# A change to a kernel

A Trainium2 kernel in Tile for eight cores. Each change is traced through the code before it is run; then its result is given, and at the end why.

## The inputs

From the reference program:

~~~python
kernel_name = 'mk_macaron_d1_jaxref_r8_359144'
~~~

The reference program's inputs, by name, type and shape, before any split over the cores:

~~~text
L0_attn_x: bfloat16 [2, 1024, 128]
L0_attn_Wq: bfloat16 [16, 128, 64]
L0_attn_Wk: bfloat16 [16, 128, 64]
L0_attn_Wv: bfloat16 [16, 128, 64]
L0_attn_Wo: bfloat16 [1024, 128]
L0_attn_gamma: bfloat16 [128]
L0_attn_beta: bfloat16 [128]
L0_ffn_shared_w1: bfloat16 [512, 128]
L0_ffn_shared_b1: bfloat16 [512]
L0_ffn_shared_w2: bfloat16 [128, 512]
L0_ffn_shared_b2: bfloat16 [128]
L0_ffn_router_w: bfloat16 [8, 128]
L0_ffn_router_b: bfloat16 [8]
L0_ffn_spec_w1: bfloat16 [8, 512, 128]
L0_ffn_spec_b1: bfloat16 [8, 512]
L0_ffn_spec_w2: bfloat16 [8, 128, 512]
L0_ffn_spec_b2: bfloat16 [8, 128]
~~~

## The kernel

This version passes the check below.

~~~python
from contextlib import ExitStack
from concourse import mybir, bass
F32 = mybir.dt.float32
BF = mybir.dt.bfloat16
U32 = mybir.dt.uint32
AF = mybir.ActivationFunctionType
OP = mybir.AluOpType
ENG = mybir.EngineType
GROUPS = [list(range(8))]
ALL = ("core_a", "core_b", "hbm")
def input_shard_spec():
    return {
        "L0_attn_x": (None, ALL, None),
        "L0_attn_Wq": (ALL, None, None),
        "L0_attn_Wk": (ALL, None, None),
        "L0_attn_Wv": (ALL, None, None),
        "L0_attn_Wo": (ALL, None),
    }
def kernel(tc, ins, outs):
    nc = tc.nc
    PS = bass.MemoryType.PSUM
    with (
        tc.tile_pool(name="const", bufs=1) as cp,
        tc.tile_pool(name="hbuf", bufs=4) as hp,
        tc.tile_pool(name="pbuf", bufs=4) as pp,
        tc.tile_pool(name="ps", bufs=2, space=PS) as ps_s,
        tc.tile_pool(name="pw", bufs=2, space=PS) as ps_w,
        tc.tile_pool(name="po", bufs=2, space=PS) as ps_o,
        tc.manual_schedule(engines={ENG.PE, ENG.Activation, ENG.DVE, ENG.Pool, ENG.SP}),
    ):
        Kernel(nc, tc, ins, outs, cp, hp, pp, ps_s, ps_w, ps_o).run()
class Kernel:
    def __init__(self, nc, tc, ins, outs, cp, hp, pp, ps_s, ps_w, ps_o):
        self.nc, self.tc, self.ins, self.out = nc, tc, ins, outs[0]
        self.cp, self.hp, self.pp, self.ps_s, self.ps_w, self.ps_o = cp, hp, pp, ps_s, ps_w, ps_o
        self.uid = 0
    def T(self, shape, dt, name):
        self.uid += 1
        return self.cp.tile(shape, dt, name=f"{name}_{self.uid}")
    def loads(self):
        nc, ins, T = self.nc, self.ins, self.T
        self.x0 = T([128, 2, 128], BF, "x0")
        nc.scalar.dma_start(out=self.x0[:], in_=ins["L0_attn_x"].rearrange("b p d -> p b d"))
        w1_s, w2_s = ins["L0_ffn_shared_w1"], ins["L0_ffn_shared_w2"]
        w1_e, w2_e = ins["L0_ffn_spec_w1"], ins["L0_ffn_spec_w2"]
        self.w1raw, self.w2 = [None] * 9, [None] * 9
        def tr1(lo, hi):
            t = T([128, (hi - lo) * 512], BF, "w1T")
            src = w1_s[:, :] if lo == 0 else w1_e[lo - 1 : hi - 1].rearrange("e f d -> (e f) d")
            nc.sync.dma_start_transpose(out=t[:], in_=src)
            for e in range(lo, hi):
                self.w1raw[e] = t[:, (e - lo) * 512 : (e - lo + 1) * 512]
        def tr2(lo, hi):
            t = T([128, 4, (hi - lo) * 128], BF, "w2T")
            src = w2_s[:, :] if lo == 0 else w2_e[lo - 1 : hi - 1].rearrange("e d f -> (e d) f")
            nc.sync.dma_start_transpose(out=t[:], in_=src)
            for e in range(lo, hi):
                self.w2[e] = t[:, :, (e - lo) * 128 : (e - lo + 1) * 128]
        self.w1p = T([128, 9, 512], BF, "w1p")
        self.rw = T([8, 128], BF, "rw")
        self.rb = T([8, 1], BF, "rb")
        self.zero = T([128, 512], BF, "zero")
        nc.vector.memset(self.zero[:], 0.0)
        self.b2 = T([128, 128], BF, "b2")
        nc.vector.memset(self.b2[:], 0.0)
        tr1(0, 1)
        nc.scalar.dma_start(out=self.rw[:], in_=ins["L0_ffn_router_w"][:, :])
        nc.scalar.dma_start(out=self.rb[:], in_=ins["L0_ffn_router_b"].rearrange("(e o) -> e o", o=1))
        tr2(0, 1)
        nc.gpsimd.dma_start(out=self.w1p[127:128, 0, :], in_=ins["L0_ffn_shared_b1"].rearrange("(o f) -> o f", o=1))
        nc.gpsimd.dma_start(out=self.w1p[127:128, 1:9, :], in_=ins["L0_ffn_spec_b1"].rearrange("(o e) f -> o e f", o=1))
        nc.gpsimd.dma_start(out=self.b2[0:8, :], in_=ins["L0_ffn_spec_b2"][:, :])
        nc.gpsimd.dma_start(out=self.b2[8:9, :], in_=ins["L0_ffn_shared_b2"].rearrange("(o d) -> o d", o=1))
        for lo, hi in ((1, 3), (3, 6), (6, 9)):
            tr1(lo, hi)
            tr2(lo, hi)
        self.wq, self.wk, self.wv = (T([128, 2, 64], BF, n) for n in ("wq", "wk", "wv"))
        self.wo = T([128, 128], BF, "wo")
        nc.sync.dma_start(out=self.wq[:], in_=ins["L0_attn_Wq"].rearrange("h d e -> d h e"))
        nc.sync.dma_start(out=self.wk[:], in_=ins["L0_attn_Wk"].rearrange("h d e -> d h e"))
        nc.sync.dma_start(out=self.wv[:], in_=ins["L0_attn_Wv"].rearrange("h d e -> d h e"))
        nc.sync.dma_start(out=self.wo[:], in_=ins["L0_attn_Wo"][:, :])
        self.gam, self.bet = T([128, 128], BF, "gam"), T([128, 128], BF, "bet")
        nc.sync.dma_start(out=self.gam[:], in_=ins["L0_attn_gamma"].rearrange("(o d) -> o d", o=1).to_broadcast([128, 128]))
        nc.sync.dma_start(out=self.bet[:], in_=ins["L0_attn_beta"].rearrange("(o d) -> o d", o=1).to_broadcast([128, 128]))
    def consts(self):
        nc, T = self.nc, self.T
        self.ident = T([128, 128], BF, "ident")
        nc.vector.memset(self.ident[:], 0.0)
        self.amat = T([128, 128], BF, "amat")
        nc.vector.memset(self.amat[:], 0.0)
        self.mhalf = T([128, 2], F32, "mhalf")
        nc.vector.memset(self.mhalf[:], -0.5)
        self.vaug = [T([128, 8, 2, 65], BF, f"vaug{b}") for b in range(2)]
        self.xnb = [T([128, 128], BF, f"xnb{b}") for b in range(2)]
        self.combp = [T([128, 128], BF, f"combp{b}") for b in range(2)]
        for b in range(2):
            nc.vector.memset(self.xnb[b][:, 127:128], 1.0)
            nc.vector.memset(self.combp[b][:], 0.0)
            nc.vector.memset(self.combp[b][:, 8:9], 1.0)
        i = self.ident[:]
        a = self.amat[:]
        nc.gpsimd.affine_select(out=a, in_=a, pattern=[[0, 128]], compare_op=OP.not_equal, fill=-1.0, base=-127, channel_multiplier=1)
        nc.gpsimd.affine_select(out=a, in_=a, pattern=[[-1, 128]], compare_op=OP.not_equal, fill=1.0, base=0, channel_multiplier=1)
        nc.gpsimd.affine_select(out=i, in_=i, pattern=[[-1, 128]], compare_op=OP.not_equal, fill=1.0, base=0, channel_multiplier=1)
        self.iota8 = T([128, 2, 2, 8], F32, "iota8")
        nc.gpsimd.iota(self.iota8[:], pattern=[[0, 4], [1, 8]], base=0, channel_multiplier=0, allow_small_or_imprecise_dtypes=True)
        for b in range(2):
            nc.gpsimd.memset(self.vaug[b][:, :, :, 64:65], 1.0)
        warm = T([128, 1], F32, "warm")
        nc.scalar.activation(warm[:], self.mhalf[:, 0:1], AF.Gelu_apprx_tanh)
    def router(self):
        nc, T = self.nc, self.T
        rwf, r127 = T([8, 128], F32, "rwf"), T([8, 1], F32, "r127")
        nc.vector.tensor_copy(r127[:], self.rw[:, 127:128])
        nc.vector.tensor_scalar(rwf[:], self.rw[:], r127[:], None, op0=OP.subtract)
        nc.vector.tensor_copy(rwf[:, 127:128], self.rb[:])
        rhl = T([8, 2, 128], BF, "rhl")
        nc.vector.tensor_copy(rhl[:, 0, :], rwf[:])
        nc.vector.tensor_tensor(rhl[:, 1, :], rwf[:], rhl[:, 0, :], op=OP.subtract)
        self.rhl = rhl
    def router_T(self):
        nc, T, rhl = self.nc, self.T, self.rhl
        prt = self.ps_w.tile([128, 2, 8], BF, name="prt", tag="w")
        for k in range(2):
            nc.tensor.transpose(prt[:, k, :], rhl[:, k, :], self.ident[0:8, 0:8])
        self.rT = T([128, 2, 8], BF, "rT")
        nc.vector.tensor_copy(self.rT[:], prt[:])
        nc.vector.tensor_scalar_mul(self.b2[0:8, :], self.b2[0:8, :], 2.0)
    def rstd(self, srcs, eps):
        nc, T = self.nc, self.T
        n = len(srcs)
        mv = T([128, n, 2], F32, "mv")
        for i, s in enumerate(srcs):
            st = T([128, 6], F32, "st")
            nc.vector.bn_stats(st[:], s)
            nc.vector.bn_aggr(mv[:, i, :], st[:])
        rs = T([128, n], F32, "rs")
        ve = T([128, n], F32, "ve")
        nc.vector.tensor_scalar_add(ve[:], mv[:, :, 1], eps)
        nc.gpsimd.tensor_tensor(rs[:], ve[:], self.mhalf[:, 0:n], op=OP.pow)
        return [(mv[:, i, 0:1], rs[:, i : i + 1]) for i in range(n)]
    def normal(self, out, src, m):
        self.nc.vector.tensor_scalar(out, src, m[0], m[1], op0=OP.subtract, op1=OP.mult)
    def transposed(self, src, out):
        pt = self.ps_w.tile([128, 128], BF, name="pt", tag="w")
        self.nc.tensor.transpose(pt[:], src, self.ident[:])
        self.nc.vector.tensor_copy(out, pt[:])
    def logits(self, xnT, n):
        nc, T = self.nc, self.T
        pl = self.ps_w.tile([128, n, 8], F32, name="pl", tag="w")
        m8, ix = T([128, n, 8], F32, "m8"), T([128, n, 8], U32, "ix")
        for i in range(n):
            for k in range(2):
                nc.tensor.matmul(pl[:, i, :], lhsT=xnT[:, i * 128 : (i + 1) * 128], rhs=self.rT[:, k, :], start=(k == 0), stop=(k == 1))
        lg = T([128, n, 8], F32, "lg")
        nc.vector.tensor_copy(lg[:], pl[:])
        for i in range(n):
            nc.vector.max(m8[:, i, :], lg[:, i, :])
            nc.vector.max_index(ix[:, i, :], m8[:, i, :], lg[:, i, :])
        ixf, df = T([128, n, 2], F32, "ixf"), T([128, n], F32, "df")
        nc.vector.tensor_tensor(df[:], m8[:, :, 0], m8[:, :, 1], op=OP.subtract)
        nc.vector.tensor_copy(ixf[:], ix[:, :, 0:2])
        eq = T([128, n, 2, 8], F32, "eq")
        wide = ixf[:].rearrange("p n (k o) -> p n k o", o=1).to_broadcast([128, n, 2, 8])
        nc.vector.tensor_tensor(eq[:], self.iota8[:, 0:n], wide, op=OP.is_equal)
        return df, eq
    def gate_weights(self, df, eq, n, halves, by_exp):
        nc, T = self.nc, self.T
        th, gw = T([128, n], F32, "th"), T([128, n, 2], F32, "gw")
        if by_exp:
            e1 = T([128, n], F32, "e1")
            nc.scalar.activation(th[:], df[:], AF.Exp, scale=-1.0)
            nc.vector.tensor_scalar(e1[:], th[:], 2.0, 2.0, op0=OP.mult, op1=OP.add)
            nc.vector.reciprocal(gw[:, :, 0], e1[:])
            nc.vector.tensor_tensor(gw[:, :, 1], gw[:, :, 0], th[:], op=OP.mult)
        else:
            nc.scalar.activation(th[:], df[:], AF.Tanh, scale=0.5)
            nc.vector.tensor_scalar(gw[:, :, 0], th[:], 0.25, 0.25, op0=OP.mult, op1=OP.add)
            nc.vector.tensor_scalar(gw[:, :, 1], th[:], -0.25, 0.25, op0=OP.mult, op1=OP.add)
        comb = T([128, n, 8], F32, "comb")
        cTs = {}
        wide = gw[:].rearrange("p n (k o) -> p n k o", o=1).to_broadcast([128, n, 2, 8])
        nc.vector.tensor_tensor(eq[:], eq[:], wide, op=OP.mult)
        nc.vector.tensor_tensor(comb[:], eq[:, :, 0, :], eq[:, :, 1, :], op=OP.add)
        for i, b in enumerate(halves):
            nc.gpsimd.tensor_copy(self.combp[b][:, 0:8], comb[:, i, :])
        return {b: comb[:, i, :] for i, b in enumerate(halves)}
    def gate_transposes(self, halves):
        nc = self.nc
        out = {}
        for b in halves:
            cT = self.T([128, 128], BF, "cT")
            self.transposed(self.combp[b][:], cT[:])
            out[b] = cT
        return out
    def warm(self, n):
        if n:
            pz = self.ps_s.tile([128, 512], F32, name="pz", tag="s")
            for _ in range(n):
                self.nc.tensor.matmul(pz[:], lhsT=self.zero[:, 0:128], rhs=self.zero[:], start=True, stop=True)
    def prep(self, e, on_act):
        nc = self.nc
        pw = self.ps_w.tile([128, 512], F32, name="pw", tag="w")
        nc.tensor.matmul(pw[:], lhsT=self.amat[:], rhs=self.w1raw[e], start=True, stop=True)
        if on_act:
            nc.scalar.copy(self.w1p[0:127, e, :], pw[0:127, :])
        else:
            nc.vector.tensor_copy(self.w1p[0:127, e, :], pw[0:127, :])
    def up(self, es, xnT, n):
        ph = self.ps_s.tile([128, 4 * len(es), n], F32, name="ph", tag="s")
        for k, e in enumerate(es):
            for c in range(4):
                self.nc.tensor.matmul(ph[:, 4 * k + c, :], lhsT=self.w1p[:, e, c * 128 : (c + 1) * 128], rhs=xnT, start=True, stop=True)
        return ph
    def gelu(self, ph, es, n):
        hb = self.hp.tile([128, 4 * len(es), n], BF, name="hb", tag="h")
        self.nc.scalar.activation(hb[:], ph[:], AF.Gelu_apprx_tanh)
        return hb
    def down(self, hb, es, halves, cT, comb, src, acc):
        nc = self.nc
        py = self.ps_o.tile([128, len(es), len(halves), 128], F32, name="py", tag="o")
        for k, e in enumerate(es):
            for i, b in enumerate(halves):
                for c in range(4):
                    nc.tensor.matmul(py[:, k, i, :], lhsT=hb[:, 4 * k + c, i * 128 : (i + 1) * 128], rhs=self.w2[e][:, c, :], start=(c == 0), stop=(c == 3 and e > 0))
                if e == 0:
                    nc.tensor.matmul(py[:, k, i, :], lhsT=cT[b][:], rhs=self.b2[:], start=False, stop=True)
        for k, e in enumerate(es):
            for i, b in enumerate(halves):
                if e == 0:
                    nc.vector.scalar_tensor_tensor(acc[b], py[:, k, i, :], 0.5, src[b], op0=OP.mult, op1=OP.add)
                else:
                    nc.vector.scalar_tensor_tensor(acc[b], py[:, k, i, :], comb[b][:, e - 1 : e], acc[b], op0=OP.mult, op1=OP.add)
    def ffn1(self, open_collective):
        T = self.T
        both = [0, 1]
        src = {b: self.x0[:, b, :] for b in both}
        xnT = T([128, 256], BF, "xnT1")
        self.warm(8)
        self.prep(0, True)
        self.warm(4)
        ms = self.rstd([src[0], src[1]], 1e-5)
        self.prep(1, True)
        self.router()
        for b in both:
            self.normal(self.xnb[b][:, 0:127], src[b][:, 0:127], ms[b])
        self.prep(2, True)
        self.router_T()
        for b in both:
            self.transposed(self.xnb[b][:], xnT[:, b * 128 : (b + 1) * 128])
        h = {}
        up = lambda e: self.up([e], xnT[:], 256)
        p0, p1 = up(0), up(1)
        df, eq = self.logits(xnT[:], 2)
        h[0] = self.gelu(p0, [0], 256)
        comb = self.gate_weights(df, eq, 2, both, False)
        self.cc = open_collective()
        h[1] = self.gelu(p1, [1], 256)
        acc = T([128, 2, 128], F32, "x1")
        self.x1 = {b: acc[:, b, :] for b in both}
        dn = lambda es, hv, hb: self.down(hb, es, hv, cT, comb, src, self.x1)
        self.prep(3, False)
        p2 = up(2)
        h[2] = self.gelu(p2, [2], 256)
        self.prep(4, False)
        cT = self.gate_transposes(both)
        dn([0], both, h[0])
        p = up(3)
        self.prep(5, False)
        dn([1], both, h[1])
        h[3] = self.gelu(p, [3], 256)
        p = up(4)
        dn([2], both, h[2])
        h[4] = self.gelu(p, [4], 256)
        self.prep(6, True)
        p = up(5)
        self.prep(7, False)
        dn([3], both, h[3])
        h[5] = self.gelu(p, [5], 256)
        pa = self.up([6, 7], xnT[:, 0:128], 128)
        self.prep(8, False)
        dn([4], both, h[4])
        ha = self.gelu(pa, [6, 7], 128)
        pb = self.up([8], xnT[:, 0:128], 128)
        hb = self.gelu(pb, [8], 128)
        dn([5], both, h[5])
        pc = self.up([6, 7], xnT[:, 128:256], 128)
        dn([6, 7], [0], ha)
        hc = self.gelu(pc, [6, 7], 128)
        pd = self.up([8], xnT[:, 128:256], 128)
        dn([8], [0], hb)
        hd = self.gelu(pd, [8], 128)
        self.ln2(0)
        dn([6, 7], [1], hc)
        self.ln2_send(0)
        dn([8], [1], hd)
        self.ln2(1)
        self.ln2_send(1)
        for b in both:
            self.x1b[b] = T([128, 128], F32, "x1b")
            self.nc.gpsimd.tensor_tensor(self.x1b[b][:], self.x1[b], self.bet[:], op=OP.add)
    def ln2(self, b):
        (m,) = self.rstd([self.x1[b]], 1e-5)
        self.xn2[b] = self.T([128, 128], BF, "xn2")
        self.normal(self.xn2[b][:], self.x1[b], m)
    def ln2_send(self, b):
        s = self.T([128, 128], BF, "xsend")
        self.transposed(self.xn2[b][:], s[:])
        n = self.cc.remote_dma_broadcast_einops(self.xa[b][:], s[:], remote_sem=self.cc.sems[b], repeat="R p f -> S p R f")
        self.cc.wait_inc(self.cc.sems[b], n, acquire=[self.xa[b][:]])
    def qkv(self, b, half, what, on_act=False):
        nc = self.nc
        xT = self.xa[b][:].rearrange("p r t -> p (r t)")
        sl = slice(half * 512, (half + 1) * 512)
        copy = nc.scalar.copy if on_act else nc.vector.tensor_copy
        if what in "qk":
            w, dst = (self.wq, self.qT[b]) if what == "q" else (self.wk, self.kT[b])
            pq = self.ps_w.tile([128, 512], F32, name="pq", tag="w")
            nc.tensor.matmul(pq[:], lhsT=w[:].rearrange("p h e -> p (h e)"), rhs=xT[:, sl], start=True, stop=True)
            copy(dst[:, sl], pq[:])
        else:
            pv = self.ps_w.tile([128, 4, 128], F32, name="pv", tag="w")
            for i in range(4):
                t0 = half * 4 + i
                nc.tensor.matmul(pv[:, i, :], lhsT=xT[:, t0 * 128 : (t0 + 1) * 128], rhs=self.wv[:].rearrange("p h e -> p (h e)"), start=True, stop=True)
            copy(self.vaug[b][:, half * 4 : half * 4 + 4, :, 0:64], pv[:].rearrange("p i (h e) -> p i h e", h=2))
    def scores(self, b, u):
        j, t0, t1 = u
        nc = self.nc
        js = slice(j * 128, (j + 1) * 128)
        s = self.ps_s.tile([128, 2, 512], F32, name="s", tag="s")
        for i in range(t0, t1):
            for h in range(2):
                hs = slice(h * 64, (h + 1) * 64)
                k = i - t0
                nc.tensor.matmul(s[:, h, k * 128 : (k + 1) * 128], lhsT=self.kT[b][hs, i * 128 : (i + 1) * 128], rhs=self.qT[b][hs, js], start=True, stop=True)
        return s
    def probs(self, u, s):
        j, t0, t1 = u
        nc, n = self.nc, t1 - t0
        p = self.pp.tile([128, 2, n * 128], BF, name="p", tag="P")
        nc.scalar.activation(p[:], s[:, :, 0 : n * 128], AF.Exp, scale=0.125)
        if t1 == j + 1:
            d = p[:, :, (n - 1) * 128 : n * 128]
            nc.gpsimd.affine_select(out=d, in_=d, pattern=[[0, 2], [1, 128]], compare_op=OP.is_ge, fill=0.0, base=0, channel_multiplier=-1)
        return p
    def av(self, b, u, p):
        j, t0, t1 = u
        nc = self.nc
        if j % 2 == 0 and t0 == 0:
            self.o = self.ps_o.tile([128, 2, 2, 65], F32, name="o", tag="o")
        for h in range(2):
            for i in range(t0, t1):
                k = i - t0
                nc.tensor.matmul(self.o[:, j % 2, h, :], lhsT=p[:, h, k * 128 : (k + 1) * 128], rhs=self.vaug[b][:, i, h, :], start=(j % 2 == 0 and h == 0 and i == 0), stop=(j % 2 == 1 and h == 1 and i == j))
    def norm(self, b, m):
        nc, o = self.nc, self.o
        rz = self.T([128, 2, 2], F32, "rz")
        nc.vector.reciprocal(rz[:], o[:, :, :, 64])
        ob = self.T([128, 2, 2, 64], BF, "ob")
        nc.vector.tensor_tensor(ob[:], o[:, :, :, 0:64], rz[:].rearrange("p a (h o) -> p a h o", o=1).to_broadcast([128, 2, 2, 64]), op=OP.mult)
        return ob
    def turn(self, ob):
        nc = self.nc
        pt = self.ps_w.tile([128, 2, 128], BF, name="pto", tag="w")
        for k in range(2):
            nc.tensor.transpose(pt[:, k, :], ob[:, k].rearrange("p h e -> p (h e)"), self.ident[:])
        oT = self.T([128, 2, 128], BF, "oT")
        nc.vector.tensor_copy(oT[:], pt[:])
        return oT
    def project(self, b, m, oT):
        nc = self.nc
        py = self.ps_w.tile([128, 2, 128], F32, name="pyo", tag="w")
        for k in range(2):
            nc.tensor.matmul(py[:, k, :], lhsT=oT[:, k, :], rhs=self.wo[:], start=True, stop=True)
        nc.vector.tensor_copy(self.ysend[b][:, 2 * m : 2 * m + 2, :], py[:])
    def send_y(self, b):
        n = self.cc.remote_dma_broadcast_einops(self.yr[b][:], self.ysend[b][:], remote_sem=self.cc.sems[2 + b], rearrange="R P S F -> S P R F")
        self.cc.wait_inc(self.cc.sems[2 + b], n, acquire=[self.yr[b][:]])
    def attention(self, b, fillers):
        units = []
        for j in range(8):
            units += [(j, 0, j + 1)] if j < 4 else [(j, 0, 4), (j, 4, j + 1)]
        n = len(units)
        S = {0: self.scores(b, units[0])}
        P = {}
        later = []
        for i in range(n + 1):
            if i < n:
                P[i] = self.probs(units[i], S[i])
            if i + 1 < n:
                S[i + 1] = self.scores(b, units[i + 1])
            for due in [x for x in later if x[0] <= i]:
                due[1]()
                later.remove(due)
            for f in fillers.get(i, []):
                f()
            if i >= 1:
                u = units[i - 1]
                self.av(b, u, P[i - 1])
                if u[0] % 2 == 1 and u[2] == u[0] + 1:
                    self.after_pair(b, u[0] // 2, i, later)
        return later
    def after_pair(self, b, m, i, later):
        ob = self.norm(b, m)
        cell = {}
        def one():
            cell["oT"] = self.turn(ob)
        def two():
            self.project(b, m, cell["oT"])
        later += [(i + 1, one), (i + 2, two)]
    def ysum(self, b):
        nc = self.nc
        py = self.ps_w.tile([128, 128], F32, name="pys", tag="w")
        for r in range(8):
            nc.tensor.matmul(py[:], lhsT=self.ident[:], rhs=self.yr[b][:, r, :], start=(r == 0), stop=(r == 7))
        y = self.T([128, 128], F32, "y")
        nc.vector.tensor_tensor(y[:], py[:], self.xn2[b][:], op=OP.add)
        return y
    def ln3(self, b, y):
        nc, T = self.nc, self.T
        (m,) = self.rstd([y[:]], 1e-3)
        yn = T([128, 128], F32, "yn")
        nc.vector.scalar_tensor_tensor(yn[:], y[:], m[0], self.gam[:], op0=OP.subtract, op1=OP.mult)
        self.x2[b] = T([128, 128], F32, "x2")
        nc.vector.scalar_tensor_tensor(self.x2[b][:], yn[:], m[1], self.x1b[b][:], op0=OP.mult, op1=OP.add)
    def ln4(self, b):
        (m,) = self.rstd([self.x2[b][:]], 1e-5)
        self.normal(self.xnb[b][:, 0:127], self.x2[b][:, 0:127], m)
    def ln4_T(self, b):
        self.xnT2[b] = self.T([128, 128], BF, "xnT2")
        self.transposed(self.xnb[b][:], self.xnT2[b][:])
    def finish(self, b):
        nc = self.nc
        osend = self.T([128, 128], BF, "osend")
        nc.vector.tensor_copy(osend[:], self.x3[b])
        n = self.cc.remote_dma_broadcast_einops(self.orec[b][:], osend[:], remote_sem=self.cc.sems[4 + b], repeat="R p f -> S p R f")
        self.cc.wait_inc(self.cc.sems[4 + b], n, acquire=[self.orec[b][:]])
        nc.sync.dma_start(out=self.out[b].rearrange("(r p) d -> p r d", p=128), in_=self.orec[b][:])
    EXPERTS = ([0, 1], [2, 3], [4, 5], [6, 7], [8])
    def run(self):
        T, tc = self.T, self.tc
        two = lambda shape, dt, name: [T(shape, dt, name + str(b)) for b in range(2)]
        self.xn2, self.x1b, self.x2, self.xnT2, self.x3 = ({} for _ in range(5))
        self.xa, self.yr, self.orec, self.ysend = (two([128, 8, 128], BF, n) for n in ("xa", "yr", "orec", "ysend"))
        self.qT, self.kT = two([128, 1024], BF, "qT"), two([128, 1024], BF, "kT")
        self.loads()
        self.consts()
        shared = [t[:] for t in self.xa + self.yr + self.orec]
        with ExitStack() as stack:
            self.ffn1(lambda: stack.enter_context(tc.collective(replica_groups=GROUPS, shared_outs=shared, sems=6)))
            for w, act in (("q", True), ("k", False), ("v", False)):
                self.qkv(0, 0, w, act)
            Q = lambda b, half, w: (lambda: self.qkv(b, half, w))
            later = self.attention(0, {0: [Q(0, 1, "q")], 1: [Q(0, 1, "k")], 2: [Q(0, 1, "v")], 6: [Q(1, 0, "q")], 8: [Q(1, 0, "k")], 10: [Q(1, 0, "v")]})
            st = {}
            def y0():
                st["y"] = self.ysum(0)
            def l3():
                self.ln3(0, st["y"])
            def lg():
                st["de"] = self.logits(self.xnT2[0][:], 1)
            def gw():
                st["comb"] = self.gate_weights(*st["de"], 1, [0], True)
            def gT():
                st["cT"] = self.gate_transposes([0])
            ends = [f for _, f in later]
            later = self.attention(
                1,
                {
                    0: [ends[0], Q(1, 1, "q")],
                    1: [ends[1], lambda: self.send_y(0), Q(1, 1, "k")],
                    2: [Q(1, 1, "v")],
                    5: [y0, l3],
                    6: [lambda: self.ln4(0)],
                    7: [lambda: self.ln4_T(0)],
                    8: [lg],
                    9: [gw],
                    11: [gT],
                },
            )
            comb, cT = st["comb"], st["cT"]
            es = self.EXPERTS
            xs = {0: self.x2[0][:]}
            self.x3[0] = T([128, 128], F32, "x3")[:]
            up = lambda b, k: self.up(es[k], self.xnT2[b][:], 128)
            ph = {0: up(0, 0)}
            later[0][1]()
            ph[1] = up(0, 1)
            later[1][1]()
            self.send_y(1)
            hb = {}
            for k in range(5):
                hb[k] = self.gelu(ph[k], es[k], 128)
                if k >= 1:
                    if k + 1 < 5:
                        ph[k + 1] = up(0, k + 1)
                    self.down(hb[k - 1], es[k - 1], [0], cT, comb, xs, self.x3)
            y1 = self.ysum(1)
            self.down(hb[4], es[4], [0], cT, comb, xs, self.x3)
            self.warm(8)
            self.ln3(1, y1)
            self.ln4(1)
            self.finish(0)
            self.ln4_T(1)
            xs[1] = self.x2[1][:]
            self.x3[1] = T([128, 128], F32, "x3")[:]
            ph = {0: up(1, 0)}
            df, eq = self.logits(self.xnT2[1][:], 1)
            ph[1] = up(1, 1)
            hb = {0: self.gelu(ph[0], es[0], 128)}
            comb = self.gate_weights(df, eq, 1, [1], False)
            cT = self.gate_transposes([1])
            for k in range(1, 5):
                hb[k] = self.gelu(ph[k], es[k], 128)
                if k + 1 < 5:
                    ph[k + 1] = up(1, k + 1)
                self.down(hb[k - 1], es[k - 1], [1], cT, comb, xs, self.x3)
            self.down(hb[4], es[4], [1], cT, comb, xs, self.x3)
            self.finish(1)
~~~

## The check

Each version is built for the chip and then run in the instruction-level simulator with its race detector on. The run must end, and the outputs must be finite and agree with the reference within bounds. A version can fail by a data race, a semaphore race, a deadlock, NaN or inf, wrong values, a read of memory that it has not written, or a refusal by the build. The simulator fills memory that was never written with NaN and refuses most reads of bytes that still belong to an earlier tile. Tile gives a tile its slot at its first write; tiles of one tag take their slots in the order in which the code first writes them, while other ready work may be reordered; a deadlock over slots is found when the kernel is built. The race detector takes semaphore waits and drains, with what follows from them, as order. Queue order serves between TensorE's matmuls and transposes, except in the row-tile case below; on another engine it does not order a compute instruction's write after an earlier compute instruction's read, whatever the distance. It also counts as data races, when nothing orders them, two engines on one PSUM bank and 32-partition quadrant, reads included; two matmuls from different row tiles of one tiling mode into one bank and quadrant; and two Pool instructions in which different Q7 cores both read or both write the same 16 partitions, the cores being counted from each operand's start partition. A wait on an engine's compute instruction covers its earlier compute instructions. Most reads of SBUF or PSUM bytes last written under another tensor's name are refused, padding included.

## Change 1, to the kernel above

~~~diff
--- before.py
+++ after.py
@@ -21,7 +21,7 @@
     PS = bass.MemoryType.PSUM
     with (
         tc.tile_pool(name="const", bufs=1) as cp,
-        tc.tile_pool(name="hbuf", bufs=4) as hp,
+        tc.tile_pool(name="hbuf", bufs=7) as hp,
         tc.tile_pool(name="pbuf", bufs=4) as pp,
         tc.tile_pool(name="ps", bufs=2, space=PS) as ps_s,
         tc.tile_pool(name="pw", bufs=2, space=PS) as ps_w,
@@ -66,14 +66,15 @@
         tr1(0, 1)
         nc.scalar.dma_start(out=self.rw[:], in_=ins["L0_ffn_router_w"][:, :])
         nc.scalar.dma_start(out=self.rb[:], in_=ins["L0_ffn_router_b"].rearrange("(e o) -> e o", o=1))
-        tr2(0, 1)
         nc.gpsimd.dma_start(out=self.w1p[127:128, 0, :], in_=ins["L0_ffn_shared_b1"].rearrange("(o f) -> o f", o=1))
         nc.gpsimd.dma_start(out=self.w1p[127:128, 1:9, :], in_=ins["L0_ffn_spec_b1"].rearrange("(o e) f -> o e f", o=1))
         nc.gpsimd.dma_start(out=self.b2[0:8, :], in_=ins["L0_ffn_spec_b2"][:, :])
         nc.gpsimd.dma_start(out=self.b2[8:9, :], in_=ins["L0_ffn_shared_b2"].rearrange("(o d) -> o d", o=1))
-        for lo, hi in ((1, 3), (3, 6), (6, 9)):
-            tr1(lo, hi)
-            tr2(lo, hi)
+        tr1(1, 5)
+        tr1(5, 9)
+        tr2(0, 1)
+        tr2(1, 5)
+        tr2(5, 9)
         self.wq, self.wk, self.wv = (T([128, 2, 64], BF, n) for n in ("wq", "wk", "wv"))
         self.wo = T([128, 128], BF, "wo")
         nc.sync.dma_start(out=self.wq[:], in_=ins["L0_attn_Wq"].rearrange("h d e -> d h e"))
@@ -233,73 +234,78 @@
                 else:
                     nc.vector.scalar_tensor_tensor(acc[b], py[:, k, i, :], comb[b][:, e - 1 : e], acc[b], op0=OP.mult, op1=OP.add)
     def ffn1(self, open_collective):
-        T = self.T
-        both = [0, 1]
-        src = {b: self.x0[:, b, :] for b in both}
-        xnT = T([128, 256], BF, "xnT1")
+        T, es = self.T, self.EXPERTS
+        src = {b: self.x0[:, b, :] for b in range(2)}
+        xnT = [T([128, 128], BF, "xnT1") for _ in range(2)]
+        up = lambda b, k: self.up(es[k], xnT[b][:], 128)
         self.warm(8)
         self.prep(0, True)
-        self.warm(4)
-        ms = self.rstd([src[0], src[1]], 1e-5)
-        self.prep(1, True)
-        self.router()
-        for b in both:
-            self.normal(self.xnb[b][:, 0:127], src[b][:, 0:127], ms[b])
-        self.prep(2, True)
+        self.warm(2)
+        for b in range(2):
+            (m,) = self.rstd([src[b]], 1e-5)
+            if b == 0:
+                self.router()
+            self.normal(self.xnb[b][:, 0:127], src[b][:, 0:127], m)
+            if b == 0:
+                self.transposed(self.xnb[b][:], xnT[b][:])
+                self.prep(1, True)
+        ph = {0: up(0, 0)}
+        self.prep(2, False)
+        self.prep(3, True)
+        h = {(0, 0): self.gelu(ph[0], es[0], 128)}
+        self.transposed(self.xnb[1][:], xnT[1][:])
+        ph[1] = up(0, 1)
         self.router_T()
-        for b in both:
-            self.transposed(self.xnb[b][:], xnT[:, b * 128 : (b + 1) * 128])
-        h = {}
-        up = lambda e: self.up([e], xnT[:], 256)
-        p0, p1 = up(0), up(1)
-        df, eq = self.logits(xnT[:], 2)
-        h[0] = self.gelu(p0, [0], 256)
-        comb = self.gate_weights(df, eq, 2, both, False)
+        self.prep(4, False)
+        self.prep(5, True)
+        h[0, 1] = self.gelu(ph[1], es[1], 128)
+        de = self.logits(xnT[0][:], 1)
+        ph[2] = up(0, 2)
+        self.prep(6, False)
+        self.prep(7, True)
+        h[0, 2] = self.gelu(ph[2], es[2], 128)
+        comb = self.gate_weights(*de, 1, [0], False)
+        ph[3] = up(0, 3)
+        self.prep(8, False)
+        h[0, 3] = self.gelu(ph[3], es[3], 128)
+        cT = self.gate_transposes([0])
+        de = self.logits(xnT[1][:], 1)
+        ph[4] = up(0, 4)
+        h[0, 4] = self.gelu(ph[4], es[4], 128)
+        comb.update(self.gate_weights(*de, 1, [1], False))
         self.cc = open_collective()
-        h[1] = self.gelu(p1, [1], 256)
         acc = T([128, 2, 128], F32, "x1")
-        self.x1 = {b: acc[:, b, :] for b in both}
-        dn = lambda es, hv, hb: self.down(hb, es, hv, cT, comb, src, self.x1)
-        self.prep(3, False)
-        p2 = up(2)
-        h[2] = self.gelu(p2, [2], 256)
-        self.prep(4, False)
-        cT = self.gate_transposes(both)
-        dn([0], both, h[0])
-        p = up(3)
-        self.prep(5, False)
-        dn([1], both, h[1])
-        h[3] = self.gelu(p, [3], 256)
-        p = up(4)
-        dn([2], both, h[2])
-        h[4] = self.gelu(p, [4], 256)
-        self.prep(6, True)
-        p = up(5)
-        self.prep(7, False)
-        dn([3], both, h[3])
-        h[5] = self.gelu(p, [5], 256)
-        pa = self.up([6, 7], xnT[:, 0:128], 128)
-        self.prep(8, False)
-        dn([4], both, h[4])
-        ha = self.gelu(pa, [6, 7], 128)
-        pb = self.up([8], xnT[:, 0:128], 128)
-        hb = self.gelu(pb, [8], 128)
-        dn([5], both, h[5])
-        pc = self.up([6, 7], xnT[:, 128:256], 128)
-        dn([6, 7], [0], ha)
-        hc = self.gelu(pc, [6, 7], 128)
-        pd = self.up([8], xnT[:, 128:256], 128)
-        dn([8], [0], hb)
-        hd = self.gelu(pd, [8], 128)
+        self.x1 = {b: acc[:, b, :] for b in range(2)}
+        dn = lambda b, k: self.down(h[b, k], es[k], [b], cT, comb, src, self.x1)
+        for k in range(5):
+            p = up(1, k)
+            if k == 1:
+                cT.update(self.gate_transposes([1]))
+            dn(0, k)
+            h[1, k] = self.gelu(p, es[k], 128)
         self.ln2(0)
-        dn([6, 7], [1], hc)
+        self.fold()
+        dn(1, 0)
+        dn(1, 1)
         self.ln2_send(0)
-        dn([8], [1], hd)
+        for k in (2, 3, 4):
+            dn(1, k)
         self.ln2(1)
-        self.ln2_send(1)
-        for b in both:
-            self.x1b[b] = T([128, 128], F32, "x1b")
-            self.nc.gpsimd.tensor_tensor(self.x1b[b][:], self.x1[b], self.bet[:], op=OP.add)
+    def fold(self):
+        nc = self.nc
+        qT, kT = self.T([128, 2, 128], BF, "wqT"), self.T([128, 128], BF, "wkT")
+        nc.gpsimd.memset(qT[:], 0.0)
+        pt = self.ps_w.tile([128, 128], BF, name="pt", tag="w")
+        nc.tensor.transpose(pt[:], self.wq[:].rearrange("p h e -> p (h e)"), self.ident[:])
+        for h in range(2):
+            hs = slice(h * 64, (h + 1) * 64)
+            nc.vector.tensor_copy(qT[hs, h, :], pt[hs, :])
+        self.transposed(self.wk[:].rearrange("p h e -> p (h e)"), kT[:])
+        pm = self.ps_w.tile([128, 2, 128], F32, name="pm", tag="w")
+        for h in range(2):
+            nc.tensor.matmul(pm[:, h, :], lhsT=qT[:, h, :], rhs=kT[:], start=True, stop=True)
+        self.wm = self.T([128, 2, 128], BF, "wm")
+        nc.vector.tensor_copy(self.wm[:], pm[:])
     def ln2(self, b):
         (m,) = self.rstd([self.x1[b]], 1e-5)
         self.xn2[b] = self.T([128, 128], BF, "xn2")
@@ -314,11 +320,10 @@
         xT = self.xa[b][:].rearrange("p r t -> p (r t)")
         sl = slice(half * 512, (half + 1) * 512)
         copy = nc.scalar.copy if on_act else nc.vector.tensor_copy
-        if what in "qk":
-            w, dst = (self.wq, self.qT[b]) if what == "q" else (self.wk, self.kT[b])
-            pq = self.ps_w.tile([128, 512], F32, name="pq", tag="w")
-            nc.tensor.matmul(pq[:], lhsT=w[:].rearrange("p h e -> p (h e)"), rhs=xT[:, sl], start=True, stop=True)
-            copy(dst[:, sl], pq[:])
+        if what != "v":
+            pq = self.ps_w.tile([128, 4, 128], F32, name="pq", tag="w")
+            nc.tensor.matmul(pq[:], lhsT=self.wm[:, what, :], rhs=xT[:, sl], start=True, stop=True)
+            copy(self.qm[b][:, half * 4 : half * 4 + 4, what, :], pq[:])
         else:
             pv = self.ps_w.tile([128, 4, 128], F32, name="pv", tag="w")
             for i in range(4):
@@ -328,21 +333,17 @@
     def scores(self, b, u):
         j, t0, t1 = u
         nc = self.nc
-        js = slice(j * 128, (j + 1) * 128)
-        s = self.ps_s.tile([128, 2, 512], F32, name="s", tag="s")
+        s = self.ps_s.tile([128, 4, 256], F32, name="s", tag="s")
         for i in range(t0, t1):
-            for h in range(2):
-                hs = slice(h * 64, (h + 1) * 64)
-                k = i - t0
-                nc.tensor.matmul(s[:, h, k * 128 : (k + 1) * 128], lhsT=self.kT[b][hs, i * 128 : (i + 1) * 128], rhs=self.qT[b][hs, js], start=True, stop=True)
+            nc.tensor.matmul(s[:, i - t0, :], lhsT=self.xa[b][:, i, :], rhs=self.qm[b][:, j].rearrange("p h s -> p (h s)"), start=True, stop=True)
         return s
     def probs(self, u, s):
         j, t0, t1 = u
         nc, n = self.nc, t1 - t0
-        p = self.pp.tile([128, 2, n * 128], BF, name="p", tag="P")
-        nc.scalar.activation(p[:], s[:, :, 0 : n * 128], AF.Exp, scale=0.125)
+        p = self.pp.tile([128, n, 2, 128], BF, name="p", tag="P")
+        nc.scalar.activation(p[:].rearrange("p n h s -> p n (h s)"), s[:, 0:n, :], AF.Exp, scale=0.125)
         if t1 == j + 1:
-            d = p[:, :, (n - 1) * 128 : n * 128]
+            d = p[:, n - 1]
             nc.gpsimd.affine_select(out=d, in_=d, pattern=[[0, 2], [1, 128]], compare_op=OP.is_ge, fill=0.0, base=0, channel_multiplier=-1)
         return p
     def av(self, b, u, p):
@@ -350,10 +351,9 @@
         nc = self.nc
         if j % 2 == 0 and t0 == 0:
             self.o = self.ps_o.tile([128, 2, 2, 65], F32, name="o", tag="o")
-        for h in range(2):
-            for i in range(t0, t1):
-                k = i - t0
-                nc.tensor.matmul(self.o[:, j % 2, h, :], lhsT=p[:, h, k * 128 : (k + 1) * 128], rhs=self.vaug[b][:, i, h, :], start=(j % 2 == 0 and h == 0 and i == 0), stop=(j % 2 == 1 and h == 1 and i == j))
+        for i in range(t0, t1):
+            for h in range(2):
+                nc.tensor.matmul(self.o[:, j % 2, h, :], lhsT=p[:, i - t0, h, :], rhs=self.vaug[b][:, i, h, :], start=(j % 2 == 0 and h == 0 and i == 0), stop=(j % 2 == 1 and h == 1 and i == j))
     def norm(self, b, m):
         nc, o = self.nc, self.o
         rz = self.T([128, 2, 2], F32, "rz")
@@ -378,15 +378,15 @@
     def send_y(self, b):
         n = self.cc.remote_dma_broadcast_einops(self.yr[b][:], self.ysend[b][:], remote_sem=self.cc.sems[2 + b], rearrange="R P S F -> S P R F")
         self.cc.wait_inc(self.cc.sems[2 + b], n, acquire=[self.yr[b][:]])
-    def attention(self, b, fillers):
+    def attention(self, b, order, fillers):
         units = []
-        for j in range(8):
+        for j in order:
             units += [(j, 0, j + 1)] if j < 4 else [(j, 0, 4), (j, 4, j + 1)]
         n = len(units)
         S = {0: self.scores(b, units[0])}
         P = {}
         later = []
-        for i in range(n + 1):
+        for i in range(n + 2):
             if i < n:
                 P[i] = self.probs(units[i], S[i])
             if i + 1 < n:
@@ -396,9 +396,9 @@
                 later.remove(due)
             for f in fillers.get(i, []):
                 f()
-            if i >= 1:
-                u = units[i - 1]
-                self.av(b, u, P[i - 1])
+            if i >= 2:
+                u = units[i - 2]
+                self.av(b, u, P[i - 2])
                 if u[0] % 2 == 1 and u[2] == u[0] + 1:
                     self.after_pair(b, u[0] // 2, i, later)
         return later
@@ -444,16 +444,21 @@
         two = lambda shape, dt, name: [T(shape, dt, name + str(b)) for b in range(2)]
         self.xn2, self.x1b, self.x2, self.xnT2, self.x3 = ({} for _ in range(5))
         self.xa, self.yr, self.orec, self.ysend = (two([128, 8, 128], BF, n) for n in ("xa", "yr", "orec", "ysend"))
-        self.qT, self.kT = two([128, 1024], BF, "qT"), two([128, 1024], BF, "kT")
+        self.qm = two([128, 8, 2, 128], BF, "qm")
         self.loads()
         self.consts()
         shared = [t[:] for t in self.xa + self.yr + self.orec]
         with ExitStack() as stack:
             self.ffn1(lambda: stack.enter_context(tc.collective(replica_groups=GROUPS, shared_outs=shared, sems=6)))
-            for w, act in (("q", True), ("k", False), ("v", False)):
+            for w, act in ((0, True), (1, False), ("v", False)):
                 self.qkv(0, 0, w, act)
             Q = lambda b, half, w: (lambda: self.qkv(b, half, w))
-            later = self.attention(0, {0: [Q(0, 1, "q")], 1: [Q(0, 1, "k")], 2: [Q(0, 1, "v")], 6: [Q(1, 0, "q")], 8: [Q(1, 0, "k")], 10: [Q(1, 0, "v")]})
+            def l2():
+                self.ln2_send(1)
+                for b in range(2):
+                    self.x1b[b] = T([128, 128], F32, "x1b")
+                    self.nc.gpsimd.tensor_tensor(self.x1b[b][:], self.x1[b], self.bet[:], op=OP.add)
+            later = self.attention(0, range(8), {0: [l2, Q(0, 1, 0)], 1: [Q(0, 1, 1)], 2: [Q(0, 1, "v")], 5: [Q(1, 0, 0)], 6: [Q(1, 0, 1)], 7: [Q(1, 0, "v")], 9: [Q(1, 1, 0)], 10: [Q(1, 1, 1)]})
             st = {}
             def y0():
                 st["y"] = self.ysum(0)
@@ -468,9 +473,10 @@
             ends = [f for _, f in later]
             later = self.attention(
                 1,
+                (2, 3, 4, 5, 6, 7, 0, 1),
                 {
-                    0: [ends[0], Q(1, 1, "q")],
-                    1: [ends[1], lambda: self.send_y(0), Q(1, 1, "k")],
+                    0: [ends[0]],
+                    1: [ends[1], lambda: self.send_y(0)],
                     2: [Q(1, 1, "v")],
                     5: [y0, l3],
                     6: [lambda: self.ln4(0)],
~~~

### Trace

1. The diff, hunk by hunk.
- `hbuf` goes from 4 to 7 slots, tag "h".
- The weight transposes are regrouped as tr1(0,1), tr1(1,5), tr1(5,9), tr2(0,1), tr2(1,5), tr2(5,9).
- `ffn1` works on 128-token halves in expert groups EXPERTS. `xnT` becomes two tiles, and preps, gates and collective opening move.
- New `fold` makes `self.wm` from Wq and Wk, using tag "w".
- `qkv` writes `qm` [128,8,2,128] in place of `qT`/`kT`.
- `scores` takes `xa` as stationary operand and `qm` as moving; `s` is [128,4,256].
- `probs` and `av` use [128,n,2,128]; `av` loops i outside h.
- `attention` gets `order`, and `av` trails by two trips.
- `run` moves `ln2_send(1)` and `x1b` into filler `l2` and shifts the fillers; batch 1 uses order 2..7,0,1.

2. Transposes. `w1_e[lo - 1 : hi - 1]` for (1,5) is rows 0..3, giving [2048,128] into [128,2048]; (5,9) takes rows 4..7. `w2_e` gives [512,512] into [128,4,512]. `self.w1raw[e]` and `self.w2[e]` are set for e = 0..8. All are issued from `nc.sync`, one stream, so the Trainium skill's corruption case of two transposing streams does not arise. Dtype stays 2-byte and partition counts are multiples of 16.

3. Is each `w1p[:, e]` written before its `up`? prep 0 and 1 precede `up(0, 0)`; 2 and 3 precede `up(0, 1)`; 4 and 5 precede `up(0, 2)`; 6 and 7 precede `up(0, 3)`; 8 precedes `up(0, 4)`. Row 127 comes from the gpsimd DMAs in `loads`. No gap.

4. Router and gates. `self.router()` runs in the b == 0 trip, `router_T` before the first `logits`, so `rT` and the doubled `b2` rows exist. `logits(xnT[0][:], 1)` slices columns 0:128 of a 128-column tile. `comb` starts as {0} and gains 1 through `update` before the down loop. `cT` has 0 before dn(0,0); `cT.update(self.gate_transposes([1]))` at k = 1 precedes dn(1,0). Both dictionaries are mutated in place, so the lambda sees the new keys.

5. Could "h" slots deadlock under the fixed engine order? First half: h[0,0..4] use 5 slots. At k = 0, `dn(0, k)` is written before `h[1, k]`, so live tiles go 5, 4, 5; after the loop h[1,0..4] are 5. The limit is 7. Later FFN parts hold two. In the "s" tag each `ph` is read by its gelu before two more are written: p(1,0) follows the gelu of ph[4], and so on. Tag "w" tiles are each drained right after they are written. Closed.

6. PSUM size: "s" holds at most 4096 B, 2 banks times 2; "w" 2 KiB times 2; "o" at most 1040 B, one bank times 2. That is 4 + 2 + 2 = 8 banks. SBUF: `qm` 2 × 4 KiB replaces 4 × 2 KiB; "h" grows 3 × 2 KiB; the fold tiles add about 1.5 KiB. The growth is small.

7. `fold` algebra. `pt` = [(h e), d]; `qT[hs, h, :]` receives the h rows, and the others stay 0 from the Pool memset, which Tile orders before the copies. PSUM and SBUF start at the same partition, 0 or 64. `kT` = [(h e), d']. pm[:, h] = qT[:,h].T @ kT = sum over e of Wq[h,d,e]Wk[h,d',e], as [d,d']. In `qkv`, wm[:, what].T @ xT gives [d', t]. In `scores`, xa[:, i].T @ qm gives [key, (h query)]. This equals the old k·q with no bias involved. Rounding moves from q and k to M and qm, the same bf16 order.

8. `qkv` operands: `pq` is [128,4,128], rhs is [128,512]. Both have 512 elements per partition, contiguous in one bank; the output merely has one more dim. Would the build object to the rank? No printed line shows such a check, and the chip sees the same 512 columns. This is left as residual doubt. The copy target `qm[b][:, half * 4 : half * 4 + 4, what, :]` is [128,4,128], matching.

9. `scores`/`probs`: block k occupies bytes 1024k to 1024k+1023, so never across a bank. Each matmul is a closed group, so `start=True` clearing the neighbour's bits loses nothing. For n = 1..3 only blocks 0:n are written, and `s[:, 0:n, :]` reads just these. The mask `p[:, n - 1]` is [128,2,128] against pattern [[0,2],[1,128]]: query minus key, as before. `av` reads `p[:, i - t0, h, :]`, consistent.

10. `av` flags with the new loop order: is the start matmul still first in the bank? For j even and t0 = 0 the first trip is i = 0, h = 0, and only that one has `start`. Others find cleared bits and overwrite, then add. `stop` falls on j odd, i = j, h = 1, the last. In order 2,3,...,7,0,1 pairs remain adjacent, so `self.o` changes only after `norm`.

11. Trailing by two: n = 12, i = 0..13. At trip i, P[i], P[i-1], P[i-2] are live: 3 of 4 slots. At i = 13 unit 11 closes the last pair, and `later` holds exactly two entries. The pair before closes at i = 9 (batch 0, due 10, 11) or i = 11 (batch 1, due 12, 13), both inside the loop. So `ends[0]`, `ends[1]`, `later[0]`, `later[1]` exist, and each `send_y` follows all four projections.

12. Reads before writes in the fillers. Batch 0: unit 4 scores at i = 3, after qm half 1 at i = 0 and 1; unit 5 (4,4,5) has `av` at i = 7, after v at i = 2. Batch 1: `l2` at i = 0 sends xa[1] and its `wait_inc` names it as acquired; qm[1] is filled at 5, 6, 9, 10 and v half 0 at 7. Attention 1 first reads qm[1][:, 2]; unit 3 (4,4,5) has `av` at i = 5, after `Q(1, 1, "v")` at i = 2. `x1b` is made in `l2`, long before `ln3`.

13. Could the cross-core waits cycle? Every core issues send 0, then send 1, then the others, in the same order, each depending only on earlier local work. sems 0..5 each serve one transfer. `xa` is written once, so its new readers in `scores` have no later overwrite inside the collective. The body of `wait_inc` is not printed.

14. Weighing: no order, slot, shape or value fault was found. The riskiest new access is `scores` reading `xa[b]` directly across remote arrivals, closed by `acquire=[self.xa[b][:]]`. Next is the 3-D output of `pq` in step 8, a possible build refusal without a printed rule. The forecast is that the version passes.

Verdict before the run: it passes the check (chance of passing: 82 in 100).

### Result

The version passed the check.

## Why change 1 passed

A near version read memory that it had not written, or went out of bounds:

~~~text
concourse.bass_interp.WorkerFailure: Worker process crashed during simulation: 1 (exit code 1), 2 (exit code 1), 3 (exit code 1), 4 (exit code 1), 5 (exit code 1), 6 (exit code 1), 8 (exit code 1)
Worker 1 raised RuntimeError: Attempt to read data for sbuf tensor qm1_10_123 (id: 15) accessed memory that's partially uninitialized
(The other workers' errors are in this exception's `raised`, and on stderr.)
~~~

From that version to this one:

~~~diff
--- before.py
+++ after.py
@@ -459,5 +459,5 @@
                     self.x1b[b] = T([128, 128], F32, "x1b")
                     self.nc.gpsimd.tensor_tensor(self.x1b[b][:], self.x1[b], self.bet[:], op=OP.add)
-            later = self.attention(0, range(8), {0: [l2, Q(0, 1, 0)], 1: [Q(0, 1, 1)], 2: [Q(0, 1, "v")], 7: [Q(1, 0, 0)], 8: [Q(1, 0, 1)], 10: [Q(1, 0, "v")]})
+            later = self.attention(0, range(8), {0: [l2, Q(0, 1, 0)], 1: [Q(0, 1, 1)], 2: [Q(0, 1, "v")], 5: [Q(1, 0, 0)], 6: [Q(1, 0, 1)], 7: [Q(1, 0, "v")], 9: [Q(1, 1, 0)], 10: [Q(1, 1, 1)]})
             st = {}
             def y0():
@@ -476,6 +476,6 @@
                 (2, 3, 4, 5, 6, 7, 0, 1),
                 {
-                    0: [ends[0], Q(1, 1, 0)],
-                    1: [ends[1], lambda: self.send_y(0), Q(1, 1, 1)],
+                    0: [ends[0]],
+                    1: [ends[1], lambda: self.send_y(0)],
                     2: [Q(1, 1, "v")],
                     5: [y0, l3],
~~~

The place most easily broken is the second half of `qm[1]`. Batch 1 runs `order` (2, 3, 4, 5, 6, 7, 0, 1), so its units begin (2,0,3), (3,0,4), (4,0,4). In `attention`, `S[i + 1] = self.scores(b, units[i + 1])` stands before `for f in fillers.get(i, [])`. Trip 1 therefore issues `scores` for (4,0,4), which reads both heads through `self.qm[b][:, j]` with j = 4, before trip 1's fillers.

The passing version has `9: [Q(1, 1, 0)], 10: [Q(1, 1, 1)]` in batch 0, so both heads of blocks 4 to 7 are written before batch 1 begins.

The near version had `Q(1, 1, 0)` in batch 1's trip 0 and `Q(1, 1, 1)` in trip 1. At the read, head 0 of block 4 was written and head 1 was not. That fits "partially uninitialized" for `qm1_10_123`; the message names no reader, but `qm` is read only in `scores`, and this is the only `scores` of batch 1 whose block was not wholly written when it was issued. The deciding rule, from the code and the check, is that a read must come after its write in the order written.

In the kernel before the change, `range(8)` delayed block 4's scores to trip 3, after the fillers of trips 0 and 1.

On a chip. No chip run of this version is shown, and a pass in the simulator leaves that open.

The trace in hindsight. The forecast was right. Step 12 decided it: "qm[1] is filled at 5, 6, 9, 10" places all four fills inside batch 0, ahead of every batch 1 score. It did not work out that unit 2's `scores` reads block 4 as early as trip 1, and step 14 named the `xa` read as the riskiest access instead.

Step 6 is false in "about 1.5 KiB": `wqT` 512, `wkT` 256 and `wm` 512 bytes make 1,280 bytes, 1.25 KiB; the conclusion stands.

The run settles step 8's doubt: the build accepts the three-dimensional `pq` output. Step 13 left `wait_inc` open; it only declares the count, and this core's later uses of `xa` wait for it. Step 13 is also false in "each depending only on earlier local work": `send_y` and `finish` send values computed from `xa` and `yr`, so they depend on the other cores' earlier sends as well. There is still no cycle, since each send needs only sends that stand before it in the common order.

To carry over. When a loop's order is changed so that a later block is used sooner, recount the trip at which each half of a buffer is first read, and whether that read is issued before or after the same trip's fillers.
